# A change to a kernel

A Trainium2 kernel in raw Bass. Each change is traced through the code before it is run; then its result is given, and at the end why.

## The inputs

The reference program's inputs, by name, type and shape:

~~~text
x: float32 [6250, 64]
src: int32 [206250]
dst: int32 [206250]
edge_attr_48: float32 [206250, 48]
edge_type_3: int32 [206250]
L0_gnn_u: float32 [1, 16]
L0_gnn_W1: float32 [112, 256]
L0_gnn_b1: float32 [256]
L0_gnn_W2: float32 [256, 64]
L0_gnn_b2: float32 [64]
L1_gnn_W: float32 [128, 64]
L1_gnn_b: float32 [64]
L2_gnn_W_att: float32 [64, 512]
L2_gnn_att_src: float32 [8, 64]
L2_gnn_att_dst: float32 [8, 64]
L2_gnn_bias_att: float32 [64]
L2_gnn_W1: float32 [64, 128]
L2_gnn_b1: float32 [128]
L2_gnn_W2: float32 [128, 64]
L2_gnn_b2: float32 [64]
L2_gnn_ln1_g: float32 [64]
L2_gnn_ln1_b: float32 [64]
L2_gnn_ln2_g: float32 [64]
L2_gnn_ln2_b: float32 [64]
L3_gnn_W_rel: float32 [3, 64, 64]
L3_gnn_W_self: float32 [64, 64]
L3_gnn_b_self: float32 [64]
~~~

## The kernel

This version passes the check below. Parts that the changes do not touch are left out, as marked.

~~~python
import concourse.bass as bass
from concourse import mybir
from contextlib import ExitStack
f32, i32, bf16 = mybir.dt.float32, mybir.dt.int32, mybir.dt.bfloat16
ALU = mybir.AluOpType
ACT = mybir.ActivationFunctionType
X = mybir.AxisListType.X
P = 128
D = 64
FE = 48
HEADS = 8
HD = HEADS * D
HALF = 26
NACC = 4
# ... lines 15 to 17 left out
QUAD = 8
RING = 6
TRING = 16
TSEMS = 4
# ... lines 22 to 39 left out
class Chain:
# ... lines 41 to 45 left out
    def prepare(self):
        used = {s[2] for s in self.steps} | ({"c", "pace"} if self.loops else set())
        self.sem = {k: self.ctx.enter_context(self.nc.semaphore(f"{self.name}_{k}")) for k in sorted(used)}
# ... lines 49 to 61 left out
    def emit(self, engine, eng, i):
        total, count = self.total(), dict.fromkeys(self.KINDS, 0)
        count["c"] = 1 if self.loops else 0
        before = "c"
        for n_step, (e, fn, kind, n, join) in enumerate(self.steps):
            if e == engine:
                if count[before]:
                    eng.wait_ge(self.sem[before], i * total[before] + count[before])
                elif n_step and self.prev:
# ... lines 71 to 104 left out
        for _ in zip(*(c.emit(engine, eng, 0) for c in chains)):
# ... lines 106 to 108 left out
def build(nc, x, src, dst, edge_attr, edge_type, w0a, b0a, w0b, b0b, w1, b1, watt, att_s, att_d, batt, wf1, bf1, wf2,
          bf2, g1, be1, g2, be2, w3, b3, out):
    N, E = x.shape[0], src.shape[0]
    T = -(-E // (P * 2 * HALF)) * 2 * HALF
# ... lines 113 to 137 left out
    acc_d = [dram(f"acc{k}", [NP + P, D]) for k in range(NACC)]
# ... lines 139 to 161 left out
    with top:
        def sb(name, shape, dt=f32, ctx=top):
            return ctx.enter_context(nc.sbuf_tensor(name, shape, dt))
        def sem(name, into=None):
            if into is None:
                return top.enter_context(nc.semaphore(name))
            into.append(nc.alloc_semaphore(name))
            return into[-1]
        def retire(sems):
            nc.clear_and_free_semaphores(sems)
            nc.all_engine_barrier()
# ... lines 173 to 250 left out
        digits = sb("dst_digits", [P, 2 * T], f32, quads)
        dlo, dhi = digits[:, 0:T], digits[:, T:2 * T]
# ... lines 253 to 255 left out
        hist = sb("hist", [P, P], f32, l0)
# ... lines 257 to 284 left out
        def clear(e, i):
# ... lines 286 to 289 left out
            e.memset(hist[:, :], 0.0)
# ... lines 291 to 296 left out
        def zero_accumulators(e, i):
            return sum((zero_table(e, acc_d[k].rearrange("(p a) f -> p (a f)", p=P)) for k in range(NACC)), [])
# ... lines 299 to 312 left out
        n_zeroed = NACC * -(-((NP + P) * D // P) // 1024)
# ... lines 314 to 350 left out
        assert NG % 2 and 2 * HS % NACC == 0
# ... lines 352 to 360 left out
        before = sb("before", [P, 1], f32, nd)
# ... lines 362 to 397 left out
        tail0.add(V, lambda e, i: e.tensor_copy(hist[0:HI, :], ps[5][0:HI, 0:P]))
        tail0.add(V, lambda e, i: e.tensor_tensor_scan(cum[0:HI, :], cum[0:HI, :], hist[0:HI, :], 0.0, ALU.mult,
# ... lines 400 to 404 left out
        tail0.add("sync", lambda e, i: [e.dma_start(end_d.rearrange("(a b) -> a b", b=P), cum[0:HI, :]),
                                        e.dma_start(cnt_d.rearrange("(a b) -> a b", b=P), hist[0:HI, :])], "hw", 2)
        tail0.add("sync", lambda e, i: [e.dma_start(endf[:, :], end_d.rearrange("(p j) -> p j", j=J)),
                                        e.dma_start(degf[:, :], cnt_d.rearrange("(p j) -> p j", j=J))], "hw", 2)
        def ends(e, i):
# ... lines 410 to 417 left out
            return e.tensor_reduce(cnt4[0:HI, :], hist[0:HI, :].rearrange("p (b d) -> p b d", d=BN), X, ALU.add)
# ... lines 419 to 501 left out
                                        e.dma_start(keep_d.rearrange("(a b) -> a b", b=P), keep4[0:KW4, :])], "hw", 2)
        tail0.add("sync", lambda e, i: e.dma_start(row4_f[:, :], row_d.rearrange("(p j) -> p j", j=J)), "hw")
        tail0.add(V, lambda e, i: e.tensor_scalar(row4_i[:, :], row4_f[:, :], -float(BN), None, ALU.add))
        tail0.prepare()
        with ExitStack() as ctx:
            attr = [sb(f"attr{h}", [P, HALF, FE], f32, ctx) for h in range(2)]
            pack = [sb(f"attr_and_one{h}", [P, HALF, FE + 1], f32, ctx) for h in range(2)]
            val = [sb(f"val{h}", [P, HS, D], f32, ctx) for h in range(2)]
            eq = [sb(f"eq{k}", [P, 4, P], f32, ctx) for k in range(2)]
            sfs = [sb(f"src_tile{h}", [P, HS], f32, ctx) for h in range(2)]
            dups = [sb(f"dups{h}", [P, HS], f32, ctx) for h in range(2)]
            scr = [sb(f"scratch{k}", [P, P], f32, ctx) for k in range(8)]
            tgt = sb("target_f", [P, HS], f32, ctx)
            ohlo = [sb(f"onehot_lo{h}", [P, HALF, P], bf16, ctx) for h in range(2)]
            ohhi = [sb(f"onehot_hi{h}", [P, HALF, HI], bf16, ctx) for h in range(2)]
            dig = [sb(f"src_digits{h}", [P, NZ, ZA + 1], f32, ctx) for h in range(2)]
            srow = [sb(f"src_rows{h}", [P, HS * P], f32, ctx) for h in range(2)]
            away = [sb(f"dst_digits_negated{n}", [P, HALF], f32, ctx) for n in range(2)]
            gap = [sb(f"digit_distance{n}", [P, 6, w], bf16, ctx) for n, w in enumerate((P, HI))]
            one = sb("one", [P, 1], f32, ctx)
            HOTG = [(k * HALF // NG, (k + 1) * HALF // NG) for k in range(NG)]
            assert max(b - a for a, b in HOTG) <= 6
            TT = -(-(T + HALF) // P)
            LOOPS = T // (2 * HALF)
            room = [part[:, :, :].rearrange("p j f -> p (j f)"), both[:, :, :].rearrange("p j f -> p (j f)")]
            taken = [0, 0]
            def borrow(k, n, dt=f32):
                w = n if dt == f32 or dt == i32 else (n + 1) // 2
                taken[k] += w
                v = room[k][:, taken[k] - w:taken[k]]
                return v if dt == f32 else v.bitcast(dt)[:, 0:n]
            spread0 = [[borrow(0, ZB * W0, bf16).rearrange("p (b f) -> p b f", f=W0) for n in range(SPLITS)] for k in range(2)]
            place0 = [borrow(0, ZA * P, bf16).rearrange("p (a c) -> p a c", c=P) for k in range(2)]
            left0 = [borrow(0, NZ * W0).rearrange("p (r f) -> p r f", f=W0) for n in range(2)]
            high0 = [borrow(1, NZ * W0, bf16).rearrange("p (r f) -> p r f", f=W0) for n in range(2)]
            HH = 2 * LOOPS
            digs = borrow(1, (HH + 1) * NZ * (ZA + 1))
            dig_v = digs[:, 0:HH * NZ * (ZA + 1)].rearrange("p (h r c) -> p h r c", r=NZ, c=ZA + 1)
            dig_i = borrow(1, HH * NZ, i32).rearrange("p (h r) -> p h r", r=NZ)
            dig_p, dig_j, dig_a = (borrow(1, HH * NZ).rearrange("p (h r) -> p h r", r=NZ) for n in range(3))
            src_z = src0f[:, 0:T].rearrange("p (h r) -> p h r", r=HALF)[:, :, HS:HALF]
            s_attr = [sem(f"l0_attr{h}") for h in range(2)]
            s_stage, s_psrc, s_eq, s_sum, s_val, s_hot, s_hist, s_dup, s_tgt, s_vfree, s_acc = (
                sem(f"l0_{n}") for n in ("staged", "src_rows", "equal", "summed", "values", "onehots", "hist",
                                         "dup", "targets", "val_free", "pace"))
            s_high, s_left, s_spread, s_z, s_dig, s_digits = (
                sem(f"l0_{n}") for n in ("high_parts", "rests", "spread", "z_added", "digits_staged", "digits"))
            s_add = [sem(f"l0_acc{k}") for k in range(NACC)]
            s_init, s_tail, s_pack = sem("l0_init"), sem("l0_tail"), sem("l0_packed")
            s_away, s_gap = sem("l0_digits_negated"), sem("l0_digit_distances")
            s_srow = [sem(f"l0_src_rows_loaded{h}") for h in range(2)]
            s_turn, s_turnc, s_turnst = (sem(f"l0_{n}") for n in ("src_turned", "src_turned_copied", "src_turned_stored"))
            assert TT * P >= T + HALF > (TT - 1) * P and 12 < TT < 17 and TT * P <= HS * P
            def turned_tiles(b):
                return range(4 * b, min(4 * b + 4, TT))
            def width(c):
                return min(P, T + HALF - c * P)
            attr_v = edge_attr[0:P * TF, :].rearrange("(p t) f -> p t f", t=TF)
            with nc.Block() as block:
                @block.sync
                def _(e):
                    def load(i, h, last=False):
                        e.wait_ge(s_pack, i * 2 + h + 1)
                        t0 = (i * 2 + h) * HALF
                        if last:
                            e.dma_start(attr[h][:, HALF - 1, :], zero[:, 0:FE]).then_inc(s_tail, 16)
                            e.wait_ge(s_tail, 16)
                            e.dma_start(attr[h][0:REST, HALF - 1, :], edge_attr[P * TF:E, :]).then_inc(s_tail, 16)
                            e.wait_ge(s_tail, 32)
                            e.dma_start(attr[h][:, 0:HALF - 1, :], attr_v[:, t0:TF, :]).then_inc(s_attr[h], 16)
                        else:
                            e.dma_start(attr[h][:, :, :], attr_v[:, bass.ds(t0, HALF), :]).then_inc(s_attr[h], 16)
                    def load_rows(i, h):
                        hh = i * 2 + h
                        e.wait_ge(s_psrc, hh * NG + NG)
                        e.dma_start(srow[h][:, :], srct_d[bass.ds(hh * HALF * P, HS * P)].partition_broadcast(P))\
                         .then_inc(s_srow[h], 16)
                    for b in range(-(-TT // 4)):
                        e.wait_ge(s_turnc, b + 1)
                        for c in turned_tiles(b):
                            e.dma_start(srct_d[c * P * P:(c * P + width(c)) * P].rearrange("(t p) -> t p", p=P),
                                        srow[1][0:width(c), c * P:(c + 1) * P]).then_inc(s_turnst, 16)
                    e.wait_ge(ch.sem["side1hw"], 16 * 4)
                    load(0, 0)
                    load(0, 1)
                    e.wait_ge(s_turnst, 16 * TT)
                    load_rows(0, 0)
                    load_rows(0, 1)
                    with e.Fori(0, LOOPS - 2) as i:
                        for h in range(2):
                            load(i + 1, h)
                            load_rows(i + 1, h)
# ... lines 594 to 600 left out
                def _(e):
# ... lines 602 to 604 left out
                    for b in range(-(-TT // 4)):
                        if b > 1:
                            e.wait_ge(s_turnc, b - 1)
# ... lines 608 to 610 left out
                        last.then_inc(s_turn, 1)
                    e.wait_ge(s_init, 1)
# ... lines 613 to 618 left out
                    with e.Fori(0, LOOPS) as i:
                        for h in range(2):
                            hh = i * 2 + h
                            e.wait_ge(s_stage, hh + 1)
                            def sums(k):
# ... lines 624 to 626 left out
                                if k == 0:
                                    e.wait_ge(s_pack, hh + 3)
# ... lines 629 to 658 left out
                def _(e):
# ... lines 660 to 667 left out
                    last.then_inc(s_init, 1)
# ... lines 669 to 672 left out
                    e.wait_ge(s_init, 1)
# ... lines 674 to 705 left out
                    def spread(hh, h, m):
# ... lines 707 to 718 left out
                    with e.Fori(0, LOOPS) as i:
                        for h in range(2):
# ... lines 721 to 723 left out
                            for k, (lo, hi) in enumerate(GROUPS):
# ... lines 725 to 737 left out
                                if k < NG - 1:
                                    spread(hh, h, k)
# ... lines 740 to 749 left out
                            for m in range(NG - 1, NZ):
                                spread(hh, h, m)
# ... lines 752 to 756 left out
                def _(e):
                    e.sem_inc(s_val, 2)
                    e.copy(sfs[0][:, :], src0f[:, 0:HS]).then_inc(s_stage, 1)
                    for b in range(-(-TT // 4)):
                        e.wait_ge(s_turn, b + 1)
# ... lines 762 to 764 left out
                        last.then_inc(s_turnc, 1)
                    e.wait_ge(s_init, 1)
                    e.sem_inc(s_pack, 2)
                    e.sem_inc(s_psrc, 2 * NG)
                    def negated(hh):
# ... lines 770 to 772 left out
                        last.then_inc(s_away, 1)
                    def hots(hh, h, k):
                        a, b = HOTG[k]
                        if k == 0:
                            e.wait_ge(s_away, hh + 1)
# ... lines 778 to 782 left out
                        last.then_inc(s_gap, 1)
                        e.wait_ge(s_gap, hh * NG + k + 1)
# ... lines 785 to 787 left out
                    def rows(i, h, k):
                        lo, hi = GROUPS[k]
                        if k == 0:
                            e.wait_ge(s_srow[h], (i + 1) * 16)
# ... lines 792 to 800 left out
                    with e.Fori(0, LOOPS) as i:
                        for h in range(2):
# ... lines 803 to 805 left out
                            e.wait_ge(s_attr[h], (i + 1) * 16)
                            e.copy(pack[h][:, :, 0:FE], attr[h][:, :, :]).then_inc(s_pack, 1)
                            e.wait_ge(s_pack, hh + 3)
# ... lines 809 to 830 left out
                def _(e):
# ... lines 832 to 834 left out
                    for k in range(NACC):
                        e.dma_start(acc_d[k][0:1, :], zero[0:1, 0:D]).then_inc(s_add[k], 16)
                    with e.Fori(0, LOOPS) as i:
                        for h in range(2):
# ... lines 839 to 841 left out
                            for r in range(HS):
                                q, k = divmod(h * HS + r, NACC)
                                e.wait_ge(s_add[k], (i * (2 * HS // NACC) + q) * 16 + 16)
                                e.sem_inc(s_acc, 1)
                                e.indirect_dma_start(acc_d[k], bass.IndirectOffsetOnAxis(ap=idx[h][:, r:r + 1], axis=0),
                                                     val[h][:, r, :], None, compute_op=ALU.add).then_inc(s_add[k], 16)
                                if r == NACC - 1:
                                    e.sem_inc(s_vfree, 1)
                    for k in range(NACC):
                        e.wait_ge(s_add[k], 16 * (LOOPS * (2 * HS // NACC) + 1))
        src_w4, dst_w4 = srcs[:, 0:KP4].bitcast(i32), digits[:, 0:KP4].bitcast(i32)
        retired4 = []
        s_win4 = [sem(f"quad_windows{w}", retired4) for w in range(KW4 // 5)]
        with ExitStack() as ctx:
            accs = [sb("agg", [P, J, D], f32, ctx), part] + [sb(f"accumulator{k}", [P, J, D], f32, ctx) for k in range(2, NACC)]
# ... lines 857 to 870 left out
            retired0 = []
            s_agg = [sem(f"mlp0_sums_loaded{c}", retired0) for c in range(NCH)]
            (s_par, s_x, s_qx, s_vx, s_rx, s_b, s_z, s_ct, s_ctc, s_up, s_hid, s_down, s_y, s_qy, s_vy, s_ry, s_h,
             s_h1) = (sem(f"mlp0_{n}", retired0) for n in (
# ... lines 875 to 882 left out
            with nc.Block() as block:
                @block.sync
                def _(e):
                    for c in range(NCH):
                        for k in range(NACC):
# ... lines 888 to 905 left out
                def _(e):
# ... lines 907 to 920 left out
                    def means(c):
                        e.wait_ge(s_agg[c], 16 * NACC)
                        n0 = 8 * c
                        a, cn, sc = agg[:, span(c), :], cntz[:, span(c)], st[:, span(c)]
                        for k in range(1, NACC):
# ... lines 926 to 1002 left out
                            square(s_x, 3 * (t + 1) + 2, 0, t + 1, s_qx, s_vx)
                        if 1 <= t < NCH + 1:
                            copy_both(t - 1)
                        if t >= 2:
                            square(s_y, 3 * (t - 2) + 3, 1, t - 2, s_qy, s_vy)
                        if t < NCH:
                            root(s_vx, 0, t, s_rx)
                        if 1 <= t < NCH + 1:
                            relu(t - 1)
                        if t >= 2:
                            root(s_vy, 1, t - 2, s_ry)
                @block.tensor
                def _(e):
                    e.wait_ge(s_par, 64)
                    for c in range(NCH):
                        e.wait_ge(s_b, c + 1)
                        e.wait_ge(s_z, 8 * c + 8)
                        for k, (a, b) in enumerate(PARTS):
                            if c:
                                e.wait_ge(s_ctc, 2 * (c - 1) + k + 1)
                            for j in range(a, b):
                                last = e.transpose(ps[k][0:D + FE, (j - a) * P:(j - a + 1) * P], both[:, c * JB + j, :],
                                                   ident[:, :])
                            last.then_inc(s_ct, 1)
                        for k, (a, b) in enumerate(PARTS):
                            e.wait_ge(s_ctc, 2 * c + k + 1)
                            if c:
                                e.wait_ge(s_hid, 2 * (c - 1) + k + 1)
                            for n in range(2):
                                last = e.matmul(ps[2 + 2 * k + n][:, 0:(b - a) * P], w0a_s[:, n * P:(n + 1) * P],
                                                ct[:, a * P:b * P], start=True, stop=True)
                            last.then_inc(s_up, 1)
                        if c > 1:
                            e.wait_ge(s_y, 3 * (c - 2) + 1)
                        for k, (a, b) in enumerate(PARTS):
                            e.wait_ge(s_hid, 2 * c + k + 1)
                            for j in range(a, b):
                                for n in range(2):
                                    last = e.matmul(ps[6 + c % 2][:, j * D:(j + 1) * D], hid[:, n, j * P:(j + 1) * P],
                                                    w0b_s[:, n, :], start=(n == 0), stop=(n == 1))
                        last.then_inc(s_down, 1)
            retire(retired0)
        nd.close()
        l0.close()
        with ExitStack() as ctx:
            NT = 2 * KW4
            HT = HP - GP
            NQD = HT // 4
            MM = 2 * HI
            CHUNK = [m * MM // (NQD - 1) for m in range(NQD)]
            table = [sb(f"counts{k}", [P, HT, HB], bf16, ctx) for k in range(2)]
            parts4 = sb("h1_parts", [P, HI, 4 * D], bf16, ctx)
            keep = sb("keep_row", [P, KP4], f32, ctx)
            h1c = table[1][:, :, :].rearrange("p k c -> p (k c)").bitcast(f32)[:, 0:HI * D].rearrange("p (h f) -> p h f", f=D)
            h1r = keep[:, 0:HI * D].rearrange("p (h f) -> p h f", f=D)
            grow = [sb(f"gathered_rows{k}", [P, GP, D], f32, ctx) for k in range(2)]
            node_t = [sb(f"gathered_node{k}", [P, GP], f32, ctx) for k in range(2)]
            gidx = [sb(f"gathered_index{k}", [P, GP], i32, ctx) for k in range(2)]
            gnode = [sb(f"gathered_onehot{k}", [P, GP, BN], f32, ctx) for k in range(2)]
            hlo = [sb(f"hot_src_lo{k}", [P, 4 if k < HOTS else 6, P], bf16, ctx) for k in range(HOTS + 1)]
            hcd = [sb(f"hot_code{k}", [P, 4 if k < HOTS else 6, HB], bf16, ctx) for k in range(HOTS + 1)]
            cols = sb("columns_bf16", [P, HB], bf16, ctx)
            colf = sb("columns", [P, HB], f32, ctx)
            code = [sb(f"codes{k}", [P, 2, HT], f32, ctx) for k in range(2)]
            w_i = sb("window_digits_i", [P, 2, P], i32, ctx)
            w_f = sb("window_digits", [P, 4, P], f32, ctx)
            w_node = w_f[:, 3, :]
            w_out = sb("window_outside", [P, P], f32, ctx)
            sums = [sb(f"quad_running{k}", [P, BN, HP], f32, ctx) for k in range(2)]
            fold = sb("fold_parts", [P, D], f32, ctx)
            outs = [t[:, 0:BN, :].rearrange("p d f -> p (d f)") for t in run]
            NA = 6
            gapc = [sb(f"code_distance{n}", [P, NA, w], bf16, ctx) for n, w in enumerate((P, HB))]
            negc = [sb(f"codes_negated{k}", [P, 2, NA], f32, ctx) for k in range(2)]
            unit = sb("one_for_codes", [P, 1], f32, ctx)
            s_gapc, s_ahot = (sem(f"quad_{n}", retired4) for n in ("code_distances", "onehots_on_act"))
            (s_ld, s_cols, s_split, s_unp, s_wt, s_code, s_hot, s_built, s_evac, s_prod, s_scan, s_post, s_postc, s_zero) = (
                sem(f"quad_{n}", retired4) for n in (
                    "loads", "columns", "parts", "unpacked", "window_t", "codes", "onehots", "built", "evacuated",
                    "product", "scanned", "post", "post_copied", "zeroed"))
            s_st4 = [sem(f"quad_stored{k}", retired4) for k in range(2)]
            s_grow = [[sem(f"quad_rows_gathered{k}_{n}", retired4) for n in range(2)] for k in range(2)]
            s_gidx, s_gnode, s_gsum, s_gpace = (sem(f"quad_{n}", retired4) for n in ("gather_index", "gather_onehot", "gather_summed", "gather_pace"))
# ... lines 1086 to 1104 left out
            with nc.Block() as block:
# ... lines 1106 to 1142 left out
                def _(e):
# ... lines 1144 to 1203 left out
                    def turn(e, i, s):
# ... lines 1205 to 1217 left out
                        elif real(i, s, 2):
# ... lines 1219 to 1233 left out
                def _(e):
# ... lines 1235 to 1263 left out
                    def turn(e, i, s):
# ... lines 1265 to 1288 left out
                        elif real(i, s, 2):
# ... lines 1290 to 1387 left out
            retire(retired4)
# ... lines 1389 to 1413 left out
        s_tile = [sem(f"l2_tiles{k}") for k in range(TSEMS)]
        EARLY = 1
        def gather_tile(e, t, to, k):
            e.indirect_dma_start(to, None, hx_d, bass.IndirectOffsetOnAxis(ap=src_col[:, t:t + 1], axis=0))\
             .then_inc(s_tile[k], 16)
        with ExitStack() as ctx:
# ... lines 1420 to 1481 left out
            (s_w, s_att, s_wlog, s_tr, s_ht, s_asd, s_pk, s_hx, s_const, s_thru, s_rows, s_cnt, s_idx,
             s_f, s_wt, s_out, s_es, s_lf, s_lt, s_lout, s_kl, s_kls, s_fresh, s_sel, s_sf, s_st, s_sc) = (
                sem(f"l2p_{n}", used) for n in (
                "weights", "att_products", "logit_weights", "h_t", "h_t_copied", "logits_stored", "packed",
# ... lines 1486 to 1500 left out
            with nc.Block() as block:
# ... lines 1502 to 1537 left out
                def _(e):
# ... lines 1539 to 1565 left out
                    for k in range(TSEMS):
                        gather_tile(e, k, gathered[:, TRING - 1, k, :], k)
                    for g in range(EARLY):
# ... lines 1569 to 1571 left out
                def _(e):
# ... lines 1573 to 1586 left out
                    def turn_pair(c):
                        e.wait_ge(s_mean, c + 1)
                        if c == 0:
                            e.wait_ge(s_copy, 1)
                            e.wait_ge(s_rows, 2)
# ... lines 1592 to 1637 left out
                    for w in range(KW):
# ... lines 1639 to 1641 left out
                        elif w == 0:
# ... lines 1643 to 1646 left out
                    for w in range(KW):
# ... lines 1648 to 1650 left out
                        elif w == 0:
# ... lines 1652 to 1730 left out
                def _(e):
# ... lines 1732 to 1736 left out
                    e.tensor_copy(thru[:, :], ps[0][:, 0:NB]).then_inc(s_rows, 1)
                    e.tensor_copy(tilerow[:, :], ps[1][:, 0:NB]).then_inc(s_rows, 1)
                    e.wait_ge(s_rows, 2)
# ... lines 1740 to 1879 left out
            retire(used)
# ... lines 1881 to 1883 left out
        with ExitStack() as ctx:
# ... lines 1885 to 1894 left out
            drop = [sb(f"max_step_{u}", [P, QUAD], f32, ctx) for u in range(2)]
            s_kept = [sem(f"l2_kept_stored{u}") for u in range(RING)]
            (s_there, s_pace, s_pace_sp, s_neq, s_as, s_tag, s_tagc, s_y, s_small, s_wrap, s_exp, s_turn, s_prob, s_sum, s_first, s_half,
             s_begun, s_step, s_run, s_slope) = (sem(f"l2_{n}") for n in (
                "tiles_there", "pace", "pace_of_signals", "node_tags", "logit_tags", "tags_t", "tags_copied", "logits", "small", "wrapped", "exps",
                "exps_t", "prob", "sums", "first_sums", "half_run", "run_begun", "run_step", "run", "slope"))
            SMALL = 9
            new8 = ps[7][:, 0:QUAD]
            y8 = banks[:, 1:3, :].rearrange("p b (r a) -> p (b r) a", a=P)
            t8 = banks[:, 3:5, :].rearrange("p b (r a) -> p (b r) a", a=P)
            def summed(r):
                return ps[5 + r // GROUP][:, r % GROUP * W1:(r % GROUP + 1) * W1]
            def at(i, u, lag):
                return i + (u + lag) // RING, (u + lag) % RING
            def real(i, u):
                return not isinstance(i, int) or 0 <= i * RING + u < NQ
            def sweep(e, turn, after):
                for u in range(RING):
                    turn(0, u)
                with e.Fori(0, ROUNDS - 2) as i:
                    for u in range(RING):
                        turn(i + 1, u)
                for u in range(RING):
                    turn(ROUNDS - 1, u)
                for u in range(after):
                    turn(ROUNDS, u)
            SMALL_SUM = "clamped from below where it is made, and the blocks and tiles that it counts are given by the shapes"
            flat = gathered[:, :, :, :].rearrange("p g r f -> p (g r f)")
            LIMIT = (TRING * QUAD - 1) * ROW
            def loaded(t, engine, low, high):
                return nc.values_load_multi_w_load_instructions(
                    t, [engine], min_val=low, max_val=high, skip_runtime_bounds_check_because=SMALL_SUM)[1]
            with nc.Block() as block:
                @block.gpsimd
                def _(e):
                    for g in range(EARLY, TU):
                        if g >= TRING:
                            if g % GATES == 0:
                                gates = loaded(gate[0:1, g:g + GATES], mybir.EngineType.Pool, 1, NQ)
                            e.wait_ge(s_sum, (gates[g % GATES] & 511) + SUMS0)
                            e.sem_inc(s_pace, 1)
                        if g >= TSEMS:
                            e.wait_ge(s_tile[g % TSEMS], 16 * QUAD * (g // TSEMS) + 16)
                            e.sem_inc(s_pace, 1)
                        for r in range(QUAD):
                            gather_tile(e, min(g * QUAD + r, T - 1), gathered[:, g % TRING, r, :], g % TSEMS)
                @block.scalar
                def _(e):
                    e.sem_inc(s_exp, 2)
                    e.sem_inc(s_prob, 1)
                    e.sem_inc(s_tagc, 1)
                    places_act = [None]
                    def load_places(i, u):
                        places_act[0] = loaded(place[0:1, bass.ds((i * RING + u) * QUAD, QUAD)], mybir.EngineType.Activation, 0, LIMIT)
                    def logit_tags(i, u):
                        j = i * RING + u
                        cols = places_act[0]
                        e.wait_ge(s_there, j + 1)
                        e.wait_ge(s_tag, j + 1)
                        for r in range(QUAD):
                            last = e.copy(tags[u % 2][:, r, 0:SPLITS * HEADS],
                                          flat[:, D + 1:][:, bass.ds(cols[r], ROW - D - 1)].bitcast(bf16))
                        last.then_inc(s_as, 1)
                    def tags_out(i, u):
                        j = i * RING + u
                        e.wait_ge(s_tag, j + 3)
                        e.wait_ge(s_y, j + 1)
                        e.copy(tagt[u % 2][:, :, :],
                               ps[0].bitcast(bf16)[:, 0:HALFQ * P].rearrange("p (h a) -> p h a", a=P)).then_inc(s_tagc, 1)
                    def slope(i, u):
                        j = i * RING + u
                        e.wait_ge(s_small, j * SMALL + SMALL + 1)
                        e.activation(lin[u % 2][:, :, :], y8, ACT.Copy, scale=0.2).then_inc(s_slope, 1)
                    def exps(i, u):
                        j = i * RING + u
                        e.wait_ge(s_small, j * SMALL + 2 * SMALL)
                        e.wait_ge(s_turn, j + 1)
                        e.wait_ge(s_run, j + 1)
                        e.activation(exp[u % 2][:, :, :], lin[u % 2][:, :, :], ACT.Exp)
                        e.activation(fade[u % 2][:, :], drop[u % 2][:, :], ACT.Exp).then_inc(s_exp, 1)
                    def prob_out(i, u):
                        j = i * RING + u
                        e.wait_ge(s_turn, j + 3)
                        e.wait_ge(s_sum, j + SUMS0 - 1)
                        e.copy(prob[u % 2][:, :, :], t8).then_inc(s_prob, 1)
                    def turn(i, u):
# ... lines 1981 to 1997 left out
                def _(e):
                    e.sem_inc(s_tag, 2)
                    e.sem_inc(s_y, 2)
                    e.sem_inc(s_turn, 2)
# ... lines 2002 to 2012 left out
                    def spread(i, u):
# ... lines 2014 to 2024 left out
                    def sums(i, u, cols):
                        j = i * RING + u
                        e.wait_ge(s_prob, j + 2)
                        for h in range(HALFQ):
                            e.wait_ge(s_half if h == 0 else s_run, j + 2)
                            for r in range(h * GROUP, (h + 1) * GROUP):
                                last = e.matmul(summed(r), prob[u % 2][:, r, :], flat[:, bass.ds(cols[r], W1)], start=True, stop=True)
                            last.then_inc(s_first if h == 0 else s_sum, 1)
                    def turn_exps(i, u):
# ... lines 2034 to 2039 left out
                        last.then_inc(s_turn, 1)
                    def turn(i, u):
                        if real(i, u):
                            spread(i, u)
# ... lines 2044 to 2053 left out
                def _(e):
# ... lines 2055 to 2065 left out
                    def small(i, u, n):
# ... lines 2067 to 2076 left out
                        elif n == 1:
# ... lines 2078 to 2080 left out
                        elif n == 2:
                            e.wait_ge(s_small, n0 + 2)
                            e.tensor_reduce(t[:, :], z[:, :, :], X, ALU.max).then_inc(s_small, 1)
                        elif n == 3:
                            e.wait_ge(s_small, n0 + 3)
                            e.tensor_tensor(t[:, :], t[:, :], self_logit[:, k8], ALU.max).then_inc(s_small, 1)
                        elif n == 4:
# ... lines 2088 to 2106 left out
                    def step(i, u, r):
# ... lines 2108 to 2115 left out
                        elif r == GROUP:
# ... lines 2117 to 2121 left out
                        e.scalar_tensor_tensor(kept[u][:, r, 0:W1], earlier, fade[u % 2][:, r:r + 1], summed(r), ALU.mult,
# ... lines 2123 to 2152 left out
                def _(e):
# ... lines 2154 to 2157 left out
                    def there(groups):
                        n = groups & 255
                        for k in range(TSEMS):
                            e.wait_ge(s_tile[k], (((n + (TSEMS - 1 - k)) >> 2) << 7) + 16)
# ... lines 2162 to 2185 left out
        with ExitStack() as ctx:
# ... lines 2187 to 2197 left out
            (s_diff, s_exp, s_den, s_w, s_self, s_mul, s_add, s_t, s_tc, s_proj, s_out, s_store, s_typ, s_par) = (
# ... lines 2199 to 2203 left out
            with nc.Block() as block:
# ... lines 2205 to 2230 left out
                def _(e):
# ... lines 2232 to 2250 left out
                    def messages(v):
# ... lines 2252 to 2265 left out
                        e.tensor_tensor(scaled[v % 2][0:BP, :, :], scaled[v % 2][0:BP, :, :], selfm[v % 2][0:BP, :, :],
                                        ALU.add).then_inc(s_add, 1)
# ... lines 2268 to 2301 left out
                def _(e):
                    for v in range(NU):
                        e.wait_ge(s_add, v + 1)
# ... lines 2305 to 2589 left out
                            for k in range(NR):
                                relate(t - 3, k)
        with ExitStack() as ctx:
            ND = 5
            NGA = HALF - ND
            LP = T // (2 * HALF)
            NDT = 2 * LP * ND
            SLOTS = HALF + 1
            NJ = J // JB
            WJ = JB * D
            WR = 3 * D
            PAIRS = [(0, 2), (2, 4), (4, ND)]
            NPR = len(PAIRS)
            NPART = 3
            CB = [(c, min(c + P, NDT)) for c in range(0, NDT, P)]
            g = [sb(f"rows_l3_{h}", [P, HALF, D], f32, ctx) for h in range(2)]
            keep, sums = (sb(n, [P, D, SLOTS], f32, ctx) for n in ("same_by_feature", "sums_by_feature"))
            parts3 = sb("h_parts", [P, NPART, J * D], bf16, ctx)
            w3_s = sb("w3_again", [D, 4 * D], f32, ctx)
            dig = sb("dense_digits", [P, 5, NDT], f32, ctx)
            dig_i = sb("dense_digits_i", [P, NDT], i32, ctx)
            code_t = sb("dense_codes_t", [P, len(CB) * P], f32, ctx)
            rowb = [sb(f"dense_code_rows{h}", [P, ND * P], f32, ctx) for h in range(2)]
            hot = [sb(f"dense_onehot{h}", [P, NJ, ND * P], bf16, ctx) for h in range(2)]
            col = sb("dense_columns", [P, NJ], f32, ctx)
            unit = sb("dense_one", [P, 1], f32, ctx)
            mask_j = sb("dense_mask_j", [P, NDT * JB], f32, ctx)
            mask_r = sb("dense_mask_r", [P, NDT * 3], f32, ctx)
            spare = hs[:, :, :].rearrange("p j f -> p (j f)")
            spent = [0]
            def borrow(n):
                spent[0] += n
                return spare[:, spent[0] - n:spent[0]]
            prod = [borrow(WJ).rearrange("p (j f) -> p j f", f=D) for b in range(2)]
            hrow = borrow(ND * D).rearrange("p (m f) -> p m f", f=D)
            hrow_t = [borrow(2 * P)[0:D, :] for k in range(NPR)]
            prod_r = borrow(2 * WR).rearrange("p (m r f) -> p m r f", r=3, f=D)
            gap = borrow(ND * P).bitcast(bf16).rearrange("p (k a) -> p k a", k=2)
            turned = banks[:, 0:4, :].rearrange("p b c -> p (b c)")[:, 0:D * SLOTS].rearrange("p (f s) -> p f s", f=D)
            l3_sems = []
            s_rows = [sem(f"l3_rows{h}", l3_sems) for h in range(2)]
            s_st = [sem(f"l3_store{h}", l3_sems) for h in range(2)]
            s_code_row = [sem(f"l3_code_rows{h}", l3_sems) for h in range(2)]
            (s_idx, s_pace, s_turned, s_scan, s_back, s_dig, s_parts, s_code, s_codec, s_codest, s_mask, s_w3, s_hot, s_tile,
             s_masked, s_hrow, s_ht, s_htc, s_rel, s_relm, s_dense, s_col, s_gap) = (sem(f"l3_{n}", l3_sems) for n in (
                "staged", "pace", "turned", "scanned", "turned_back", "digits", "parts", "codes_turned", "codes_copied",
                "codes_stored", "masks", "weights", "onehots", "tiles", "tiles_masked", "h_rows", "h_rows_turned",
                "h_rows_t_copied", "relations", "relations_masked", "dense_rows", "columns", "gaps"))
            HOT_RUNS = [(0, 2), (2, 4), (4, 6), (6, NJ)]
            NH = len(HOT_RUNS)
            def count(i, h):
                return i * 2 + h
            def before(i, h, n=1):
                k = h - n
                return i + k // 2, k % 2
            def real(i, h):
                return not isinstance(i, int) or 0 <= 2 * i + h < 2 * LP
            def sweep(turn, after):
                def run_all(e):
                    for h in range(2):
                        turn(e, 0, h)
                    with e.Fori(0, LP - 2) as i:
                        for h in range(2):
                            turn(e, i + 1, h)
                    for h in range(2):
                        turn(e, LP - 1, h)
                    for h in range(after):
                        turn(e, LP, h)
                return run_all
            def bank_t(k):
                return ps[6][0:D, k * 2 * P:(k + 1) * 2 * P] if k < 2 else ps[7][0:D, 2 * WR:2 * WR + P]
            with nc.Block() as block:
                @block.scalar
                def _(e):
                    def stage_index(hh, h):
                        e.copy(idx[h][:, :], src_i[:, bass.ds(hh * HALF, HALF)]).then_inc(s_idx, 1)
                    def onehots(i, h, lo, hi):
                        n = count(i, h)
                        if lo == 0:
                            e.wait_ge(s_code_row[h], i * 16 + 16)
                            if not isinstance(i, int) or i:
                                e.wait_ge(s_tile, (n - 1) * ND)
                        for q in range(lo, hi):
                            a, b = HOT_RUNS[q]
                            if q or not isinstance(n, int) or n:
                                e.wait_ge(s_hot, n * NH + q)
                            for k in range(a, b):
                                last = e.activation(gap[:, k - a, :], rowb[h][:, :], ACT.Square, bias=col[:, k:k + 1])
                            last.then_inc(s_gap, 1)
                            e.wait_ge(s_gap, n * NH + q + 1)
                            e.activation(hot[h][:, a:b, :], gap[:, 0:b - a, :], ACT.Relu, bias=unit[:, 0:1], scale=-1.0)\
                             .then_inc(s_hot, 1)
                    def body(i, h, more):
                        hh = i * 2 + h
                        if more:
                            onehots(i + 1, h, 0, 2)
                        e.wait_ge(s_rows[h], i * 16 * NGA + 16 * NGA)
                        e.wait_ge(s_dense, hh * NPR + NPR)
                        e.wait_ge(s_scan, hh + 1)
                        e.copy(turned[:, :, 0], sums[:, :, HALF])
                        e.copy(turned[:, :, 1:SLOTS], g[h][:, :, :].rearrange("p r f -> p f r"))
                        e.copy(keep[:, :, 1:SLOTS], bc(same[:, bass.ds(hh * HALF, HALF)].unsqueeze(1), [P, D, HALF]))\
                         .then_inc(s_turned, 1)
                        if more:
                            e.wait_ge(s_turned, hh + 1)
                            stage_index(hh + 2, h)
                            onehots(i + 1, h, 2, NH)
                        e.wait_ge(s_scan, hh + 2)
                        e.wait_ge(s_st[h], i * 16 + 16)
                        e.copy(run[h][:, :, :], sums[:, :, 1:SLOTS].rearrange("p f r -> p r f")).then_inc(s_back, 1)
                    e.sem_inc(s_back, 1)
                    for h in range(2):
                        stage_index(h, h)
                    e.wait_ge(s_col, NJ + 1)
                    e.wait_ge(s_parts, 2 * NPART - 1)
                    for h in range(2):
                        onehots(0, h, 0, NH)
                    with e.Fori(0, LP - 1) as i:
                        for h in range(2):
                            body(i, h, True)
                    for h in range(2):
                        body(LP - 1, h, False)
                @block.gpsimd
                def _(e):
                    with e.Fori(0, LP) as i:
                        for h in range(2):
                            hh = i * 2 + h
                            e.wait_ge(s_idx, hh + 1)
                            e.sem_inc(s_pace, 1)
                            for r in range(NGA):
                                e.indirect_dma_start(g[h][:, r, :], None, y3_d,
                                                     bass.IndirectOffsetOnAxis(ap=idx[h][:, r:r + 1], axis=0))\
                                 .then_inc(s_rows[h], 16)
                @block.sync
                def _(e):
                    for h in range(2):
                        e.dma_start(per_edge(run_d)[:, h:h + 1, :], xs[:, 0:1, :]).then_inc(s_st[h], 16)
                    e.dma_start(w3_s[:, :], w3).then_inc(s_w3, 16)
                    e.wait_ge(s_codec, len(CB))
                    for a, b in CB:
                        e.dma_start(srct_d[a * P:b * P].rearrange("(t p) -> t p", p=P), code_t[0:b - a, a:a + P])\
                         .then_inc(s_codest, 16)
                    e.wait_ge(s_codest, 16 * len(CB))
                    def load(i, h):
                        e.dma_start(rowb[h][:, :], srct_d[bass.ds(count(i, h) * ND * P, ND * P)].partition_broadcast(P))\
                         .then_inc(s_code_row[h], 16)
                    def store(i, h):
                        e.wait_ge(s_back, count(i, h) + 2)
                        e.dma_start(per_edge(run_d)[:, bass.ds(count(i, h) * HALF, HALF), :], run[h][:, :, :])\
                         .then_inc(s_st[h], 16)
                    def load_ahead(i, h):
                        e.wait_ge(s_hot, count(i, h) * NH + NH)
                        load(i + 1, h)
                    for h in range(2):
                        load(0, h)
                    for h in range(2):
                        e.wait_ge(s_st[h], 16)
                    load_ahead(0, 0)
                    with e.Fori(0, LP - 2) as i:
                        load_ahead(i, 1)
                        store(i, 0)
                        load_ahead(i + 1, 0)
                        store(i, 1)
                    load_ahead(LP - 2, 1)
                    for i in (LP - 2, LP - 1):
                        for h in range(2):
                            store(i, h)
                    for h in range(2):
                        e.wait_ge(s_st[h], 16 * (LP + 1))
                @block.vector
                def _(e):
                    e.memset(sums[:, :, HALF:SLOTS], 0.0)
                    e.memset(keep[:, :, 0:1], 0.0).then_inc(s_scan, 1)
                    e.sem_inc(s_masked, 2)
                    e.sem_inc(s_hrow, 2)
                    e.sem_inc(s_htc, NPR)
                    def digits():
                        row, typ, p, j1, code = (dig[:, n, :] for n in range(5))
                        e.tensor_copy(row.rearrange("p (h r) -> p h r", r=ND),
                                      src_i[:, :].rearrange("p (h r) -> p h r", r=HALF)[:, :, NGA:HALF]).then_inc(s_dig, 1)
# ... lines 2770 to 2820 left out
                    def select(i, h, m):
                        t, b = count(i, h) * ND + m, (h + m) % 2
                        k = [m < hi for lo, hi in PAIRS].index(True)
                        e.wait_ge(s_tile, t + 1)
# ... lines 2825 to 2837 left out
                    def relation(i, h, k):
# ... lines 2839 to 2851 left out
                        e.tensor_reduce(g[h][:, NGA + lo:NGA + hi, :],
# ... lines 2853 to 2883 left out
                    digits()
# ... lines 2885 to 2889 left out
                def _(e):
# ... lines 2891 to 2899 left out
                    def tile(i, h, m):
# ... lines 2901 to 2909 left out
                        last.then_inc(s_tile, 1)
# ... lines 2911 to 2946 left out
            retire(l3_sems)
        with ExitStack() as ctx:
# ... lines 2949 to 2952 left out
            s_carry, s_keep, s_add, s_both, s_done, s_out = (sem(f"nodes3_{n}") for n in (
                "carried", "masked", "carry_added", "own_added", "summed", "stored"))
            def span(c):
                return slice(c * JB, (c + 1) * JB)
            with nc.Block() as block:
# ... lines 2958 to 2971 left out
                def _(e):
                    for c in range(NCH):
# ... lines 2974 to 2979 left out
                        e.tensor_tensor(part3, part3, tiles(ps[c], JB), ALU.add).then_inc(s_add, 1)
                        e.wait_ge(s_add, c + 1)
# ... lines 2982 to 3028 left out
~~~

## The check

Each version is built for the chip and then run in the instruction-level simulator with its race detector on. The run must end, and the outputs must be finite and agree with the reference within bounds. A version can fail by a data race, a semaphore race, a deadlock, NaN or inf, wrong values, a read of memory that it has not written, or a refusal by the build. The simulator fills memory that was never written with NaN and refuses most reads of bytes that still belong to an earlier tile.

## Change 1, to the kernel above

~~~diff
--- before.py
+++ after.py
@@ -1933,10 +1933,13 @@
                                 gates = loaded(gate[0:1, g:g + GATES], mybir.EngineType.Pool, 1, NQ)
                             e.wait_ge(s_sum, (gates[g % GATES] & 511) + SUMS0)
                             e.sem_inc(s_pace, 1)
-                        if g >= TSEMS:
-                            e.wait_ge(s_tile[g % TSEMS], 16 * QUAD * (g // TSEMS) + 16)
-                            e.sem_inc(s_pace, 1)
                         for r in range(QUAD):
+                            if r > 1:
+                                e.wait_ge(s_tile[g % TSEMS], 16 * QUAD * (g // TSEMS) + 16 * r)
+                                e.sem_inc(s_pace, 1)
+                            elif g > EARLY:
+                                e.wait_ge(s_tile[(g - 1) % TSEMS], 16 * QUAD * ((g - 1) // TSEMS) + 16 * (QUAD + r))
+                                e.sem_inc(s_pace, 1)
                             gather_tile(e, min(g * QUAD + r, T - 1), gathered[:, g % TRING, r, :], g % TSEMS)
                 @block.scalar
                 def _(e):
~~~

### Trace

1. The diff has one hunk, in the `gpsimd` body of the block that owns `s_tile`.
   - Removed: from group 4 on, the wait `s_tile[g % TSEMS] >= 16 * QUAD * (g // TSEMS) + 16`, with its `s_pace` increment.
   - Added for `r > 1`: a wait on the group's own semaphore at `128 * (g // 4) + 16 * r`.
   - Added for `r` of 0 or 1 with `g > EARLY`: a wait on the previous group's semaphore at `128 * ((g - 1) // 4) + 16 * (8 + r)`.
   - Each added wait has an `s_pace` increment. The gathers, their destinations `gathered[:, g % TRING, r, :]` and the gate on `s_sum` do not change.

2. The base of the counts. `gather_tile(e, k, gathered[:, TRING - 1, k, :], k)` gives each of the four semaphores one priming 16. Each group then adds 8 × 16 = 128 to `s_tile[g % 4]`. The body of `for g in range(EARLY)` is left out; the consumer's formula `(((n + (TSEMS - 1 - k)) >> 2) << 7) + 16` agrees with group 0 adding 128 to `s_tile[0]`.

3. Can a wait ask for more than has been issued? Group 1, `r = 2`: issued on `s_tile[1]` are 16 + 32 = 48, and 32 is asked. At `r = 7`, 128 are issued and 112 asked. Group 2, `r = 0`: 144 issued on `s_tile[1]`, 128 asked; `r = 1` asks 144. Group 21, `r = 2`: 5 × 128 + 16 + 32 = 688 issued, 672 asked. Group `TU - 1` follows the same formula. No wait exceeds earlier issues, so no new deadlock appears from these counts.

4. Does the ring's reuse lose its guard? For `g >= TRING` the wait `s_sum >= (gates[g % GATES] & 511) + SUMS0` stays in front of all eight gathers. Overwriting a slot still being read is guarded as before. The index column `min(g * QUAD + r, T - 1)` and the operands are unchanged, so bounds and legality close here.

5. What did the removed wait do? It made group `g` start only once everything earlier on its semaphore had landed: group 4 asked `s_tile[0] >= 144`, which is the priming gather plus group 0. Thus 144 in `there` could be reached only by those. For later groups the new `r = 1` wait replaces this: group 2, `r = 1` asks `s_tile[1] >= 144`, all of group 1, before group 5 adds to it.

6. Does that replacement cover group 0? Group 1 fails `g > EARLY` because 1 > 1 is false, so it has no wait on `s_tile[0]`. Groups 2, 3 and 4 with `r < 2` wait on semaphores 1, 2 and 3; their `r > 1` waits for groups 2 and 3 are on semaphores 2 and 3. Group 4 therefore issues tiles 0 and 1 on `s_tile[0]` with no printed wait in this loop for group 0's 144. Whether those 32 could help fill the consumer's wait for 144 is not worked out here. Whether a left-out line already waits for group 0 is not visible either, so this fault is only a doubt.

7. Does a wait inside a group name definite increments? Take group 5 on `s_tile[1]`. Group 2, `r = 1` has established 144. Tiles 0 and 1 add 32, and at `r = 2` the wait is 128 + 32 = 160. Only 16 of the 32 outstanding are needed, and nothing has waited for tile 0 before tile 1 is issued. Tile 0's sixteen, tile 1's sixteen, or a mixture of both can meet 160.

8. Could issue order on the Pool queue settle that? The Trainium skill says that DMA completion is not ordered by issue on a queue: engines finish independently, and two DMAs in flight on one semaphore let the later one's early completions fill the earlier one's count. So 160 does not mean tile 0 has landed. At `r = 3` the wait is 176 of 192 issued, and at `r = 7` 240 of 256; each leaves a different increment free to be the missing one.

9. The same holds for group 1, `r = 2`, where 32 of 48 is asked, even if the priming gather has landed. It also holds for the wait at `r = 0`: group 2 asks 128 of 144 on `s_tile[1]`. The waits only pace the queue, and the data consumer still asks for full groups, so values need not go wrong. The ambiguity is in the semaphore.

10. Weighing: the partial waits occur in every group from 1 on, whatever the schedule, and each can be met by different DMA increments. Group 0, with no printed wait on `s_tile[0]`, is a second point, left as a doubt. Ring reuse, operands and totals hold. The forecast is a semaphore race, first at group 1's `r = 2` wait on `s_tile[1]`.

Verdict before the run: it fails with a semaphore race (chance of passing: 12 in 100).

### Result

The version failed with a semaphore race.

~~~text
SemaphoreRace: Pool (I-7336) waits for semaphore $142 l2_tiles1 >= 32, which can be met by Pool (I-7331) (incremented it to 32) and also by Pool (I-7334) (incremented it to 48): on hardware the wait may pass after either.
~~~

## Trying a fix

Steps 7 to 9 found this fault: group 1, `r = 2` asks `l2_tiles1 >= 32` while three gathers total 48, hence the message's two possible incrementers. Every wait must name everything issued on its semaphore; step 6's missing wait for group 0 needs the same cure.

~~~diff
--- before.py
+++ after.py
@@ -1935,9 +1935,9 @@
                             e.sem_inc(s_pace, 1)
                         for r in range(QUAD):
-                            if r > 1:
-                                e.wait_ge(s_tile[g % TSEMS], 16 * QUAD * (g // TSEMS) + 16 * r)
+                            if r and r % 2 == 0:
+                                e.wait_ge(s_tile[g % TSEMS], 16 * QUAD * (g // TSEMS) + 16 * (r + 1))
                                 e.sem_inc(s_pace, 1)
-                            elif g > EARLY:
-                                e.wait_ge(s_tile[(g - 1) % TSEMS], 16 * QUAD * ((g - 1) // TSEMS) + 16 * (QUAD + r))
+                            elif r == 0:
+                                e.wait_ge(s_tile[(g - 1) % TSEMS], 16 * QUAD * ((g - 1) // TSEMS) + 16 * (QUAD + 1))
                                 e.sem_inc(s_pace, 1)
                             gather_tile(e, min(g * QUAD + r, T - 1), gathered[:, g % TRING, r, :], g % TSEMS)
~~~

Group 1 asks 144 of `s_tile[0]`, then 48, 80 and 112 of `s_tile[1]`, each exactly what has been issued. Later gathers follow these waits, so full-group consumer counts stay definite, and at most two of the loop's gathers remain outstanding. No count exceeds earlier issues. The risk is group 0's left-out body, whose total of 144 is inferred from the consumer, and an ordering of the priming gathers that is not printed. Chance of passing: 88 in 100.

The patched version passed the check.

The run confirms the pairwise waits for everything issued on their semaphore; the patched version was not run on a chip. The patch cures the fault but gives up the rolling overlap: each pair drains before the next starts. "Every wait must name everything issued" is too strong: an increment may stay uncounted if it is ordered after the wait or after the counted ones. Group 0's need of the same cure is a guess at left-out lines, and its wait was not tested alone.

## Why change 1 failed

Among DMAs in flight on one semaphore, a wait may leave an increment uncounted only if that increment is ordered after the wait or after the counted ones. The Trainium skill's page on DMA gives the ground: DMAs in flight on one semaphore finish independently. Before the change, `if g >= TSEMS:` asked for everything issued on the semaphore: group 4 asked `s_tile[0]` for 144 of 144.

On a chip the named wait only paces issue: tile 2 goes to its own slot, the ring is still gated by `s_sum`, and `there` asks for whole groups. Passing early at this wait therefore corrupts nothing in the printed lines (not run). Neither run shows harm from group 4's early adds to `s_tile[0]`.

The trace in hindsight. The forecast was right. Step 9 decided it, "32 of 48 is asked" at group 1, `r = 2`, resting on step 8's statement that issue order is not completion order. Step 7 showed the same shape in group 5: 160 asked of 176 issued. Steps 3, 5 and 7 hold.

Step 6's doubt about group 0 rested on left-out lines. Neither run settles it: the message names only `l2_tiles1`, and the patched version adds the wait together with the others. There group 1 waits for `s_tile[0]` at 144, before group 4 adds to it. Step 2 inferred group 0's 128 from the consumer's formula.

To carry over. When waits are added between DMAs that share a semaphore, compare each threshold with everything that may have been issued on it by then; a threshold below that total is ambiguous unless every uncounted increment is ordered after the counted ones.
